# A change to a kernel

A Trainium2 kernel in raw Bass. Each change is traced through the code before it is run; then its result is given, and at the end why.

## The inputs

From the reference program:

~~~python
kernel_name = 'mk_gnn_resnorm_d1_gnn_r32_a475a3'
~~~

The reference program's inputs, by name, type and shape:

~~~text
x: float32 [3125, 128]
src: int32 [53125]
dst: int32 [53125]
edge_attr_64: float32 [53125, 64]
L0_gnn_eps: float32 [3]
L0_gnn_edge_W: float32 [3, 64, 128]
L0_gnn_edge_b: float32 [3, 128]
L0_gnn_W1: float32 [3, 128, 128]
L0_gnn_b1: float32 [3, 128]
L0_gnn_bn_g: float32 [3, 128]
L0_gnn_bn_b: float32 [3, 128]
L0_gnn_bn_mean: float32 [3, 128]
L0_gnn_bn_var: float32 [3, 128]
L0_gnn_W2: float32 [3, 128, 128]
L0_gnn_b2: float32 [3, 128]
L0_gnn_ln_g: float32 [128]
L0_gnn_ln_b: float32 [128]
~~~

## The kernel

This version passes the check below. Parts that the changes do not touch are left out, as marked.

~~~python
import concourse.bass as bass
from concourse import mybir
from contextlib import ExitStack
NODES, FEAT, EDGE_FEAT, LAYERS, EDGES = 3125, 128, 64, 3, 53125
EPS = 1e-5
P = 128
BANK_COLS = 512
QUAD = 4
BLOCK_QUADS = 4
BLOCK_TILES = QUAD * BLOCK_QUADS
BLOCK_EDGES = BLOCK_TILES * P
BODIES = -(-EDGES // (2 * BLOCK_EDGES))
# ... lines 13 to 16 left out
SORT_TILES = BODIES * BLOCK_TILES
LAYER_QUADS = BODIES * BLOCK_QUADS
# ... lines 19 to 23 left out
OVERLAP = BANK_COLS - NODE_TILE
GROUP = BANK_COLS // FEAT
# ... lines 26 to 30 left out
SLICE = NODES // SLICES
# ... lines 32 to 41 left out
SRT_COLS = LAYERS * FEAT + 2
# ... lines 43 to 46 left out
REL_BODY = 10
UNSORTED = (3, 7, 11)
SPREAD = {(body - BLOCK_QUADS + at // BLOCK_QUADS, at % BLOCK_QUADS): (body, n) for body in UNSORTED
# ... lines 50 to 63 left out
def served(j):
    return sum(body < j for body in UNSORTED)
# ... lines 66 to 80 left out
def build(nc, x, attr, src, dst, dst_first, tabs, edge_w, edge_b, vecs, w1, w2, b2, ln_g, ln_b, tables, srt, ep, relrow, kept, hotrow, out):
# ... lines 82 to 85 left out
    with ExitStack() as ctx:
        def sb(name, shape, dt=f32):
            return ctx.enter_context(nc.sbuf_tensor(name, shape, dt))
        def sem(name):
            return ctx.enter_context(nc.semaphore(name))
# ... lines 91 to 97 left out
        z_sum = sb("z_sum", [P, (NODE_TILES - 1) * NT + BANK_COLS])
# ... lines 99 to 113 left out
        eb_all = sb("eb_all", [P, LAYERS, FEAT])
# ... lines 115 to 122 left out
        zeros_b = sb("zeros_b", [1, BANK_COLS], bf16)
# ... lines 124 to 133 left out
        iota_i = first_use(BANK_COLS, i32)
        iota_f = sb("iota_f", [P, BANK_COLS])
# ... lines 136 to 155 left out
        meta_u = z_sum[:, 0:2 * SORT_TILES].rearrange("p (c d) -> p c d", d=2)
# ... lines 157 to 163 left out
        relc = z_sum[:, (NODE_TILES - 1) * NT + BANK_COLS - 2 * P:]
# ... lines 165 to 172 left out
        stage_s = region[:, 0:BLOCK_QUADS * QUAD * SRT_COLS].rearrange("p (q t c) -> p q t c", q=BLOCK_QUADS, t=QUAD)
# ... lines 174 to 196 left out
        ps = ctx.enter_context(nc.psum_tensor("ps", [P, 8 * BANK_COLS], f32))
        def bank(b, n=BANK_COLS):
            return ps[:, b * BANK_COLS:b * BANK_COLS + n]
# ... lines 200 to 203 left out
        def y_cols(h):
            return ps[0:NT, 7 * BANK_COLS + h * FEAT:7 * BANK_COLS + (h + 1) * FEAT]
        def rel_cols(b):
            return bank(b)[:, BANK_COLS - P:]
        def tail_zh(h, second):
            return bank(h)[:, second * P:second * P + NT]
        def tail_y(h):
            return ps[0:NT, h * BANK_COLS + 2 * P:h * BANK_COLS + 2 * P + FEAT]
# ... lines 212 to 223 left out
        wf_loaded = sem("wf_loaded")
        weights_loaded = sem("weights_loaded")
        attr_loaded = [sem(f"attr_loaded{n}") for n in range(ATTR_SLOTS)]
        ident_zero = sem("ident_zero")
        iota_made = sem("iota_made")
        consts_ready = sem("consts_ready")
        one_ready = sem("one_ready")
        ranks_filled = sem("ranks_filled")
        pos_ready = sem("pos_ready")
        misfit_ready = sem("misfit_ready")
        misfit_sum = sem("misfit_sum")
        flag_ready = sem("flag_ready")
        eps_ready = sem("eps_ready")
        bn_std_ready = sem("bn_std_ready")
        tables_ready = sem("tables_ready")
        es_filled = sem("es_filled")
        es_taken = sem("es_taken")
        scattered = [sem(f"scattered{n}") for n in range(BLOCK_QUADS)]
        stored_plain = [sem(f"stored_plain{n}") for n in range(BLOCK_QUADS)]
        ep_filled = sem("ep_filled")
        ep_taken = sem("ep_taken")
        ep_stored = [sem(f"ep_stored{n}") for n in range(2)]
        meta_loaded = sem("meta_loaded")
        relc_ready = sem("relc_ready")
        relT_filled = sem("relT_filled")
        relT_ready = sem("relT_ready")
        rel_stored = sem("rel_stored")
        hots_made = sem("hots_made")
        hots_stored = sem("hots_stored")
        hots_loaded = [sem(f"hots_loaded{n}") for n in range(BLOCK_QUADS)]
        relB_loaded = [[sem(f"relB_loaded{slot}{n}") for n in range(2)] for slot in range(2)]
        es_loaded = [sem(f"es_loaded{n}") for n in range(BLOCK_QUADS)]
        epl_loaded = [sem(f"epl_loaded{n}") for n in range(BLOCK_QUADS)]
        gathered = [sem(f"gathered{n}") for n in range(BLOCK_QUADS)]
# ... lines 258 to 309 left out
        g_used = sem("g_used")
        g_layer = sem("g_layer")
        g_step = sem("g_step")
        waits_passed = {name: sem(f"waits_passed_{name}") for name in ("sp", "pool", "act", "dve", "pe")}
        block = ctx.enter_context(nc.Block())
        def wait_alone(eng, name, semaphore, value):
            eng.wait_ge(semaphore, value)
            eng.sem_inc(waits_passed[name], 1)
        def one(array, l):
            return array[:, bass.ds(l, 1), :].rearrange("p a d -> p (a d)")
        def groups():
            return [slice(g * GROUP, min((g + 1) * GROUP, NODE_TILES)) for g in range(GROUPS)]
        def quad_at(l, j, q):
            return l * LAYER_QUADS + j * BLOCK_QUADS + q
        def rows_stored(eng, q, bodies):
            eng.wait_ge(scattered[q], (bodies - served(bodies)) * 16 * QUAD)
            if served(bodies):
                eng.wait_ge(stored_plain[q], served(bodies) * 16 * QUAD)
        def half_of(n, half):
            return 2 * n + half + 1
        def load_attr(eng, n):
            j, q, slot = n // BLOCK_QUADS, n % BLOCK_QUADS, n % ATTR_SLOTS
            eng.dma_start(attr_x[:, slot, :], attr[j * P:(j + 1) * P, q * QUAD * P:(q + 1) * QUAD * P]
                          ).then_inc(attr_loaded[slot], 16)
        def load_slices(eng, table, n, part):
            a, b = CHUNKS[n]
            some = slice(*TABLE_ROWS[part])
            eng.dma_start(xs[some, a * FEAT:b * FEAT].rearrange("p (k d) -> p k d", d=FEAT),
                          table[0:NODES, :].rearrange("(p k) d -> p k d", k=SLICES)[some, a:b, :]
                          ).then_inc(xs_loaded[n], 16)
        def sorted_quad(g, q):
            return srt[g * BLOCK_EDGES + q * QUAD * P:g * BLOCK_EDGES + (q + 1) * QUAD * P, :]
        @block.sync
        def _(sp):
            sp.dma_start(src_i[:, :], src).then_inc(src_loaded, 16)
            sp.dma_start(tab[:, :], tabs).then_inc(edges_loaded, 16)
            sp.dma_start(dst_i[:, :], dst).then_inc(edges_loaded, 16)
            sp.dma_start(first_i[:, :], dst_first).then_inc(edges_loaded, 16)
            for n in range(ATTR_SLOTS):
                load_attr(sp, n)
            def store_unsorted(j, q):
                sp.wait_ge(es_taken, half_of(j * BLOCK_QUADS + q + 1, 1))
                for t in range(QUAD):
                    at = j * BLOCK_EDGES + (q * QUAD + t) * P
                    sp.dma_start(srt[at:at + P, :], stage_s[:, q, t, :]).then_inc(stored_plain[q], 16)
            def staged(j, q):
                n = j * BLOCK_QUADS + q
                sp.wait_ge(es_filled, half_of(n, 1))
                sp.wait_ge(ep_filled, half_of(n, 1))
                if n + ATTR_SLOTS < LAYER_QUADS:
                    load_attr(sp, n + ATTR_SLOTS)
                if j in UNSORTED:
                    store_unsorted(j, q)
                sp.wait_ge(ep_taken, half_of(n + 1, 1))
                sp.dma_start(ep[j * P:(j + 1) * P, :].rearrange("p (l c) -> p l c", l=LAYERS)
                             [:, :, q * QUAD * FEAT:(q + 1) * QUAD * FEAT],
                             stage_p[:, q % 2, :].rearrange("p (l c) -> p l c", l=LAYERS)
                             ).then_inc(ep_stored[q % 2], 16)
            def load_meta(g):
                for q in range(BLOCK_QUADS):
                    rows_stored(sp, q, g + 1)
# ... lines 371 to 377 left out
            def store_rel(piece):
                tiles = min(SORT_TILES - piece * P, P)
                sp.wait_ge(relT_ready, piece + 1)
                sp.dma_start(relrow[piece * P:piece * P + tiles, :], relT[0:tiles, piece, :]).then_inc(rel_stored, 16)
            def load_rel(j, h):
# ... lines 383 to 386 left out
                sp.dma_start(relB[:, j % 2, h, :], relrow[at:at + HALF, :].rearrange("t e -> (t e)").unsqueeze(0)
                             .to_broadcast([P, HALF * P])).then_inc(relB_loaded[j % 2][h], 16)
            def load_sorted(v, q):
                l, j = divmod(v, BODIES)
# ... lines 391 to 393 left out
            def load_other(v, q):
                l, j = divmod(v, BODIES)
# ... lines 396 to 404 left out
            def load_scatter(v, q):
                l, j = divmod(v, BODIES)
# ... lines 407 to 437 left out
            with sp.If(general == 0):
                for j in range(BODIES):
                    for q in range(BLOCK_QUADS):
# ... lines 441 to 443 left out
                        if q == 1 and j == REL_BODY:
# ... lines 445 to 449 left out
                    if j == REL_BODY:
# ... lines 451 to 453 left out
                sp.wait_ge(ep_stored[0], 16 * (LAYER_QUADS // 2 + 1))
                for q in range(3):
                    load_sorted(0, q)
                sp.wait_ge(ep_stored[1], 16 * (LAYER_QUADS // 2 + 1))
# ... lines 458 to 462 left out
                for v in range(1, VISITS):
                    l, j = divmod(v, BODIES)
                    for q in range(BLOCK_QUADS):
# ... lines 466 to 477 left out
                        if l >= 1 and j == 0 and q == 1:
                            sp.wait_ge(table_early, 16 * EARLY_NODES * l)
                            sp.wait_ge(g_filled, l * LAYER_QUADS + BLOCK_QUADS)
# ... lines 481 to 523 left out
        def _(pool):
            nc.gpsimd.iota(iota_i[:, :], pattern=[[1, BANK_COLS]], base=0, channel_multiplier=0).then_inc(iota_made, 1)
# ... lines 526 to 528 left out
            nc.gpsimd.iota(bank_i[:, :, :].rearrange("p (i h) k -> p i h k", h=2),
                           pattern=[[0, BODIES], [BANK_COLS, 2], [0, BLOCK_QUADS + 1]],
                           base=BLOCK_QUADS * BANK_COLS, channel_multiplier=0).then_inc(iota_made, 1)
            nc.gpsimd.memset(ident[:, :], 0.0).then_inc(ident_zero, 1)
            pool.wait_ge(ident_zero, 1)
            nc.gpsimd.affine_select(out=ident[:, :], in_=ident[:, :], compare_op=ALU.not_equal, fill=1.0,
                                    base=0, pattern=[[-1, P]], channel_multiplier=1).then_inc(iota_made, 1)
            def gather(l, source, j, q):
                for t in range(QUAD):
                    c = (2 * j + 1) * BLOCK_TILES + q * QUAD + t
                    pool.indirect_dma_start(
                        rows[:, q, t * FEAT:(t + 1) * FEAT], None, source,
                        bass.IndirectOffsetOnAxis(ap=src_i[:, c:c + 1], axis=0),
                    ).then_inc(gathered[q], 16)
            def gather_s(l, source, j, q):
                at = UNSORTED.index(j)
                if at >= 1:
                    pool.wait_ge(s_added, quad_at(l, UNSORTED[at - 1], q) + BLOCK_QUADS + 1)
                elif l >= 1:
                    pool.wait_ge(s_added, quad_at(l - 1, UNSORTED[-1], q) + BLOCK_QUADS + 1)
                elif q == 0:
                    pool.wait_ge(ep_taken, half_of(LAYER_QUADS, 1))
                    pool.wait_ge(es_taken, half_of(LAYER_QUADS, 1))
                for t in range(QUAD):
                    c = 2 * j * BLOCK_TILES + q * QUAD + t
                    pool.indirect_dma_start(
                        rows_s[q][:, t * FEAT:(t + 1) * FEAT], None, source,
                        bass.IndirectOffsetOnAxis(ap=src_i[:, c:c + 1], axis=0),
                    ).then_inc(gathered_s[q], 16)
            pool.wait_ge(src_loaded, 16)
            for q in range(BLOCK_QUADS):
                gather(0, x, 0, q)
            pool.wait_ge(flag_ready, 1)
            general = pool.value_load(flag[0:1, 0:1])
            with pool.If(general == 0):
                for j in range(BODIES):
                    for n, (a, _) in enumerate(RANK_GROUPS):
                        if j == a:
                            pool.wait_ge(pos_ready, n + 1)
                    for q in range(0 if j in UNSORTED else BLOCK_QUADS):
                        for t in range(QUAD):
                            if t % 2 == 0:
                                pool.wait_ge(es_taken, half_of(j * BLOCK_QUADS + q + 1, t // 2))
                            c = j * BLOCK_TILES + q * QUAD + t
                            pool.indirect_dma_start(
                                srt, bass.IndirectOffsetOnAxis(ap=pos_i[:, c:c + 1], axis=0),
                                stage_s[:, q, t, :], None).then_inc(scattered[q], 16)
                for l, source in enumerate([x] + tables):
                    if l >= 1:
                        pool.wait_ge(table_early, 16 * EARLY_NODES * l)
                        pool.wait_ge(table_ready, 16 * (NODE_TILES - EARLY_NODES) * l)
                    for j in range(BODIES):
                        for q in range(BLOCK_QUADS):
                            if l + j >= 1:
                                pool.wait_ge(p_added, (l * BODIES + j) * BLOCK_QUADS + q - BLOCK_QUADS + 1)
                                gather(l, source, j, q)
                            if (j, q) in SPREAD:
                                gather_s(l, source, *SPREAD[j, q])
            with pool.Else():
                for q in range(BLOCK_QUADS):
                    pool.wait_ge(gathered[q], 16 * QUAD)
# ... lines 590 to 601 left out
        def _(act):
            act.dma_start(wf[:, :], edge_w.rearrange("p l d -> p (l d)")).then_inc(wf_loaded, 16)
            act.dma_start(we[:, :, :], edge_w[0:EDGE_FEAT, :, :]).then_inc(weights_loaded, 16)
            for to, of in ((eb_all, edge_b), (vec, vecs), (w1_all, w1), (w2_all, w2), (b2_rows, b2)):
# ... lines 606 to 617 left out
            def staged(j, q):
                n = j * BLOCK_QUADS + q
                if j >= 1:
                    rows_stored(act, q, j)
                c = j * BLOCK_TILES + q * QUAD
                nc.scalar.activation(stage_s[:, q, :, LAYERS * FEAT:LAYERS * FEAT + 2], meta_u[:, c:c + QUAD, :],
                                     ACT.Copy)
                for half in range(2):
                    tiles = slice(2 * half, 2 * half + 2)
                    act.wait_ge(es_filled, half_of(n, half))
                    nc.scalar.activation(stage_s[:, q, tiles, 0:LAYERS * FEAT],
                                         ps[:, 0:QUAD * BANK_COLS].rearrange("p (t c) -> p t c", t=QUAD)
                                         [:, tiles, 0:LAYERS * FEAT], ACT.Copy).then_inc(es_taken, 1)
            def relu_s(l, j, q):
                act.wait_ge(s_added, l * LAYER_QUADS + j * BLOCK_QUADS + (q + BLOCK_QUADS + 1))
                nc.scalar.activation(terms[:, q, :], terms[:, q, :], ACT.Relu).then_inc(s_relu, 1)
            def relu_p(l, j, q):
                act.wait_ge(p_added, l * LAYER_QUADS + j * BLOCK_QUADS + (q + 1))
                nc.scalar.activation(terms[:, BLOCK_QUADS + q, :], terms[:, BLOCK_QUADS + q, :],
                                     ACT.Relu).then_inc(p_relu, 1)
            def widen(l, j, q):
                packed = hots[:, q, :].bitcast(f8)
                wait_alone(act, "act", hots_loaded[q], (l * BODIES + (j + 1)) * 16)
                wait_alone(act, "act", s_done, l * LAYER_QUADS + j * BLOCK_QUADS + (q + BLOCK_QUADS - 1))
                nc.scalar.activation(hot_s[:, q % 2, :], packed[:, 0:QUAD * SORT_WINDOW], ACT.Copy).then_inc(hs_ready, 1)
                wait_alone(act, "act", p_done, l * LAYER_QUADS + j * BLOCK_QUADS + (q + BLOCK_QUADS - 1))
# ... lines 644 to 648 left out
            def last_hots(j, h):
# ... lines 650 to 653 left out
                else:
                    for q in range(BLOCK_QUADS):
                        rows_stored(act, q, BODIES)
# ... lines 657 to 687 left out
            def body(l, j, nodes, last=False, final=False, builds=False):
# ... lines 689 to 705 left out
                    last_hots(j + 1, 1)
                if nodes:
                    deviation(l, *a, b[0])
                    deviation(l, *b, b[0])
                if not last:
                    relus(l, j + 1, 0)
                if nodes and final:
                    final_deviation(*a)
                    final_deviation(*b)
                elif nodes:
                    features(l, *a, stored)
                    features(l, *b, stored)
            with act.If(general == 0):
                for j in range(BODIES):
# ... lines 720 to 726 stand in the diff
                    nc.scalar.activation(w1_cur[:, :], one(w1_all, l), ACT.Copy).then_inc(w1_ready, 1)
                    relus(l, 0, 0)
                    if l == 0:
                        for j in range(BODIES - 1):
                            body(l, j, j >= 2, builds=True)
                    else:
                        with act.Fori(0, 2) as j:
                            body(l, j, False)
                        with act.Fori(2, BODIES - 1) as j:
                            body(l, j, True, final=final)
                    body(l, BODIES - 1, True, last=True, final=final)
                    first = NODE_TILES - TAIL
                    for h in range(TAIL):
                        hidden(l, first + h, h, first + h, tail_zh)
# ... lines 741 to 791 left out
                                          ).then_inc(table_ready, 16)
                    act.sem_inc(g_step, 1)
                for g, ts in enumerate(groups()):
                    act.wait_ge(last_var, g + 1)
                    nc.scalar.activation(std[:, ts], mean_var[:, ts, 1], ACT.Sqrt, bias=eps_col[0:NT, :]).then_inc(last_std, 1)
        @block.vector
        def _(dve):
            done = [0]
            def step(ins):
                done[0] += 1
                ins.then_inc(dve_step, 1)
                dve.wait_ge(dve_step, done[0])
            nc.vector.memset(eps_col[:, :], EPS).then_inc(eps_ready, 1)
            nc.vector.memset(ones[:, :], 1.0)
            nc.vector.memset(zeros_b[:, :], 0.0)
            nc.vector.memset(b2_split[:, :, :], 0.0)
            step(nc.vector.memset(ones_b[:, :], 1.0))
            for semaphore, value in ((es_taken, 2), (ep_taken, 2), (ep_stored[0], 16), (ep_stored[1], 16),
                                     (g_filled, BLOCK_QUADS), (s_added, BLOCK_QUADS), (s_done, BLOCK_QUADS),
                                     (p_done, BLOCK_QUADS), (gg_taken, BLOCK_QUADS), (g_used, 1)):
                dve.sem_inc(semaphore, value)
            for words in scan:
                nc.vector.memset(words[:, :, 0:SCAN_PAD + 1], 0.0)
            dve.wait_ge(src_loaded, 16)
            dve.wait_ge(iota_made, 5)
            sources = meta_u[:, :, 0]
            nc.vector.tensor_copy(part_f[:, :], part_i[:, :])
            nc.vector.tensor_copy(iota_f[:, :], iota_i[:, :])
            step(nc.vector.tensor_copy(sources.rearrange("p (j t) -> p j t", t=BLOCK_TILES), even_blocks(src_i[:, :])))
            nc.vector.tensor_scalar(tri[:, :], iota_f[:, 0:P], part_f[:, :], None, ALU.is_gt)
            step(nc.vector.tensor_scalar(bucket[:, :], sources, 1.0 / SLICES, -0.48, ALU.mult, ALU.add))
            step(nc.vector.tensor_scalar(bucket[:, :], bucket[:, :], MAGIC, None, ALU.add))
            step(nc.vector.tensor_scalar(bucket[:, :], bucket[:, :], MAGIC, None, ALU.subtract))
            step(nc.vector.scalar_tensor_tensor(bucket[:, :], bucket[:, :], -float(SLICES), sources, ALU.mult, ALU.add))
            some_slices = [P, BODIES, QUAD, SLICES]
            for q in range(BLOCK_QUADS):
                tiles = slice(q * QUAD, (q + 1) * QUAD)
                nc.vector.tensor_tensor(
                    one_s.rearrange("p (g t) s -> p g t s", t=BLOCK_TILES)[:, :, tiles, :],
                    iota_f[:, 0:SLICES].unsqueeze(1).unsqueeze(1).to_broadcast(some_slices),
                    bucket[:, :].rearrange("p (g t) -> p g t", t=BLOCK_TILES)[:, :, tiles].unsqueeze(3)
                    .to_broadcast(some_slices), ALU.is_equal).then_inc(one_ready, 1)
# ... lines 834 to 837 left out
            step(nc.vector.tensor_tensor(col_f[:, :], first_f[:, 0:EDGE_TILES:QUAD], base_i[:, :], ALU.add))
            cols_by_block = col_f[:, :].rearrange("p (j two k) -> p j two k", two=2, k=BLOCK_QUADS)
            nc.vector.tensor_copy(meta_u[:, :, 1].rearrange("p (j t) -> p j t", t=BLOCK_TILES), even_blocks(dst_rel[:, :]))
# ... lines 841 to 846 left out
            def same(a, b, part):
                n = b - a
                shape = [P, n, BLOCK_TILES, BLOCK_TILES]
# ... lines 850 to 852 left out
                if part == 0:
                    step(nc.vector.tensor_tensor(equal, of.unsqueeze(3).to_broadcast(shape),
                                                 of.unsqueeze(2).to_broadcast(shape), ALU.is_equal))
                elif part == 1:
                    step(nc.vector.tensor_tensor(equal, equal, mask.unsqueeze(1).to_broadcast(shape), ALU.mult))
                else:
                    step(nc.vector.tensor_reduce(rank[:, a * BLOCK_TILES:b * BLOCK_TILES],
                                                 scratch[:, 0:n * 256].rearrange("p (c u) -> p c u", u=BLOCK_TILES),
                                                 AX.X, ALU.add))
            def places(a, b, part):
                n = (b - a) * BLOCK_TILES
                picked = scratch[:, 0:n * SLICES]
                columns = slice(a * BLOCK_TILES, b * BLOCK_TILES)
                if part == 0:
                    step(nc.vector.tensor_tensor(
                        picked.rearrange("p (g t s) -> p g t s", t=BLOCK_TILES, s=SLICES),
                        one_s[:, a * BLOCK_TILES:b * BLOCK_TILES, :].rearrange("p (g t) s -> p g t s", t=BLOCK_TILES),
                        starts[:, a:b, :].unsqueeze(2).to_broadcast([P, b - a, BLOCK_TILES, SLICES]), ALU.mult))
                elif part == 1:
                    step(nc.vector.tensor_reduce(pos_f[:, columns], picked.rearrange("p (c s) -> p c s", s=SLICES),
                                                 AX.X, ALU.add))
                elif part == 2:
                    step(nc.vector.tensor_tensor(pos_f[:, columns], pos_f[:, columns], rank[:, columns], ALU.add))
# ... lines 876 to 880 left out
            for n in range(5):
                of, to, back = scan[n % 2], scan[1 - n % 2], SCAN_PAD - 2 ** n
                step(nc.vector.tensor_tensor(to[:, :, SCAN_PAD:], of[:, :, SCAN_PAD:], of[:, :, back:back + SLICES], ALU.add))
            counted = scan[1][:, :, SCAN_PAD:]
            nc.vector.tensor_tensor(starts[:, :, :], bank(0, BODIES * SLICES).rearrange("p (g s) -> p g s", s=SLICES),
                                    tab[:, C_BASE:C_BASE + BODIES].unsqueeze(2).to_broadcast([P, BODIES, SLICES]), ALU.add)
            step(nc.vector.tensor_tensor(margin[:, :, :], counted, tab[:, C_LOW:C_LOW + SLICES].unsqueeze(1)
                                         .to_broadcast([P, BODIES, SLICES]), ALU.subtract))
            step(nc.vector.tensor_reduce(ends[:, 6:7], margin[:, :, :], AX.XY, ALU.min))
            step(nc.vector.tensor_tensor(margin[:, :, 1:SLICES], counted[:, :, 1:SLICES],
                                         tab[:, C_HIGH:C_HIGH + SLICES - 1].unsqueeze(1)
                                         .to_broadcast([P, BODIES, SLICES - 1]), ALU.subtract))
            step(nc.vector.tensor_reduce(ends[:, 7:8], margin[:, :, 1:SLICES], AX.XY, ALU.max))
            for n, (limit, compare) in enumerate((
                    (SORT_WINDOW, ALU.is_ge), (WINDOW, ALU.is_ge), (0, ALU.is_lt), (BANK_COLS - SORT_WINDOW, ALU.is_gt),
                    (BANK_COLS - WINDOW, ALU.is_gt), (0, ALU.is_lt), (0, ALU.is_lt), (0, ALU.is_gt))):
                ins = nc.vector.tensor_scalar(misfits[:, n:n + 1], ends[:, n:n + 1], float(limit), None, compare)
            step(ins)
            nc.vector.tensor_reduce(misfit[:, :], misfits[:, :], AX.X, ALU.add).then_inc(misfit_ready, 1)
            step(nc.vector.tensor_tensor(starts[:, :, :], starts[:, :, :], counted, ALU.add))
            dve.wait_ge(misfit_sum, 1)
            nc.vector.tensor_copy(flag[:, :], ps[0:1, 2 * BANK_COLS:2 * BANK_COLS + 1]).then_inc(flag_ready, 1)
            dve.wait_ge(flag_ready, 1)
            general = dve.value_load(flag[0:1, 0:1])
            def columns_of_windows():
                step(nc.vector.tensor_copy(bank_f[:, :, :], bank_i[:, :, :]))
                step(nc.vector.tensor_tensor(bank_f[:, :, 0:BLOCK_QUADS], bank_f[:, :, 0:BLOCK_QUADS],
                                             col_f[:, :].rearrange("p (b k) -> p b k", k=BLOCK_QUADS), ALU.add))
# ... lines 909 to 911 left out
            def normalisation():
# ... lines 913 to 918 left out
                step(nc.vector.tensor_tensor(bn_bias[:, :], bn_bias[:, :], vec[:, :, 2], ALU.add))
                step(nc.vector.tensor_scalar(eps1[:, :], vec[:, :, 5], 1.0, None, ALU.add))
            def bias_part(n):
                left = b2_rows if n == 0 else b2_rest
                step(nc.vector.tensor_copy(b2_part[:, :, :], left[:, :, :]))
                step(nc.vector.scalar_tensor_tensor(b2_split[:, :, :], b2_part[:, :, :], ident[0:B2_PARTS, n:n + 1],
                                                    b2_split[:, :, :], ALU.mult, ALU.add))
                step(nc.vector.tensor_tensor(b2_rest[:, :, :], left[:, :, :], b2_part[:, :, :], ALU.subtract))
            def staged(n):
                shape = [P, 2, LAYERS, FEAT]
                dve.wait_ge(ep_stored[n % 2], 16 * (n // 2 + 1))
                for half in range(2):
                    tiles = slice(2 * half, 2 * half + 2)
                    dve.wait_ge(ep_filled, half_of(n, half))
                    nc.vector.tensor_tensor(
                        stage_p[:, n % 2, :].rearrange("p (l t d) -> p t l d", l=LAYERS, t=QUAD)[:, tiles],
# ... lines 935 to 940 stand in the diff
                        dve.wait_ge(hots_stored, 16 * g)
                    dve.wait_ge(meta_loaded, 16 * (g + 1))
                for at, window, relative in (
                        (0, SORT_WINDOW, meta_s[:, g * BLOCK_TILES:(g + 1) * BLOCK_TILES, 1]),
                        (QUAD * SORT_WINDOW, WINDOW,
                         dst_rel[:, (2 * g + 1) * BLOCK_TILES:(2 * g + 2) * BLOCK_TILES])):
                    shape = [P, stop - first, QUAD, window]
                    made = hot_stage[:, first:stop, at // 2:(at + QUAD * window) // 2].bitcast(f8)
                    ins = nc.vector.tensor_tensor(
                        made.rearrange("p q (t w) -> p q t w", w=window),
                        iota_f[:, 0:window].unsqueeze(1).unsqueeze(1).to_broadcast(shape),
                        relative.rearrange("p (q t) -> p q t", t=QUAD)[:, first:stop, :].unsqueeze(3).to_broadcast(shape),
                        ALU.is_equal, saturate=False)
                if stop == BLOCK_QUADS:
# ... lines 955 to 961 left out
            def split_x(l, chunks=range(len(CHUNKS)), steps=range(3)):
                def columns(n):
                    a, b = CHUNKS[n]
                    return slice(a * FEAT, b * FEAT), (b - a) * FEAT
                def biased(n):
                    dve.wait_ge(xs_loaded[n], (l + 1) * (16 * len(TABLE_ROWS)))
                    c, width = columns(n)
                    shape = [SLICE, width // FEAT, FEAT]
                    blocks = xs[0:SLICE, c].rearrange("p (k d) -> p k d", d=FEAT)
                    nc.vector.tensor_tensor(blocks, blocks, eb_all[0:SLICE, bass.ds(l, 1), :].to_broadcast(shape),
                                            ALU.add).then_inc(x_biased, 1)
# ... lines 973 to 989 left out
            def build_hots(j, h, first=0, stop=SPANS):
                if first == 0:
# ... lines 992 to 995 left out
                    elif j == 1:
                        for q in range(BLOCK_QUADS):
                            rows_stored(dve, q, BODIES)
# ... lines 999 to 1006 left out
                elif stop == SPANS - 1:
                    ins.then_inc(hot_here[j % 2][h], 8)
            def quad(l, j, q):
                return l * LAYER_QUADS + j * BLOCK_QUADS + q
            def add_s(l, j, q):
                dve.wait_ge(es_loaded[q], (l * BODIES + (j + 1)) * 16)
                if j in UNSORTED:
                    dve.wait_ge(gathered_s[q], (l * len(UNSORTED) + served(j) + 1) * (16 * QUAD))
                else:
                    dve.wait_ge(g_filled, quad(l, j, q) + (BLOCK_QUADS + 1))
                of = rows_s[q] if j in UNSORTED else bank(q)
                nc.vector.tensor_tensor(terms[:, q, :], of, terms[:, q, :], ALU.add).then_inc(s_added, 1)
            def add_p(l, j, q):
# ... lines 1020 to 1022 left out
                nc.vector.tensor_tensor(mine, rows[:, q, :], mine, ALU.add).then_inc(p_added, 1)
            def flush(l, j, h, first=False):
# ... lines 1025 to 1028 left out
                if first:
                    nc.vector.tensor_copy(z_sum[:, 0:BANK_COLS], z_bank(h)).then_inc(z_summed, 1)
                else:
                    nc.vector.tensor_tensor(z_sum[:, bass.ds(s * NT, OVERLAP)], z_sum[:, bass.ds(s * NT, OVERLAP)],
                                            z_bank(h)[:, 0:OVERLAP], ALU.add)
# ... lines 1034 to 1037 left out
            def node_sum(l, t, h, upto, tail=False, zh=zh_cols):
                dve.wait_ge(z_summed, l * BLOCKS + (min(t + 2, BLOCKS) if tail else t + 2))
                dve.wait_ge(xT_ready, node(l, upto))
                nc.vector.tensor_tensor(zT[:, h, :], zh(h, 0), z_sum[:, bass.ds((t + 1) * NT, NT)],
                                        ALU.add).then_inc(z_ready, 1)
# ... lines 1043 to 1047 left out
            def node_norm(l, t, h, upto, y=y_cols):
# ... lines 1049 to 1054 left out
                nc.vector.scalar_tensor_tensor(norm[:, h, :], norm[:, h, :], rstd[:, h:h + 1], b_rows[0:NT, :],
                                               ALU.mult, ALU.add).then_inc(norm_ready, 1)
            def final_sum(t, h, loaded, slot):
                dve.wait_ge(x_first_loaded[slot], loaded)
                dve.wait_ge(norm_ready, node(LAYERS - 1, t))
                nc.vector.scalar_tensor_tensor(one(x_cur, t), norm[:, h, :], 0.0, x_first[:, slot, h % 2, :],
                                               ALU.max, ALU.add).then_inc(fin_added, 1)
# ... lines 1062 to 1072 left out
            def body(l, j, flushes, nodes, builds, last=False, final=None, visit=None):
                a, b = (j * 2 - 4, 0), (j * 2 - 3, 1)
                def turn(q):
# ... lines 1076 to 1078 left out
                    elif not last:
# ... lines 1080 to 1109 left out
                    node_stats(l, *b, b[0])
                if builds and not last:
                    build_hots(j + 1, 1, 2, SPANS - 1)
                if nodes:
                    node_norm(l, *a, b[0])
                    node_norm(l, *b, b[0])
                if nodes and final:
                    slot, loaded = visit
                    final_sum(*a, loaded, slot)
                    final_sum(*b, loaded, slot)
            before_branch = done[0]
            with dve.If(general == 0):
                dve.wait_ge(weights_loaded, 16 * 8)
                for part in range(3):
                    same(*RANK_GROUPS[0], part)
# ... lines 1125 to 1130 stand in the diff
                            same(*RANK_GROUPS[group], n - start)
                        elif start + 3 <= n < start + RANK_STEPS:
                            places(*RANK_GROUPS[group], n - start - 3)
                    if n == 8:
                        columns_of_windows()
                        normalisation()
                    if 9 <= n < 9 + B2_PARTS:
                        bias_part(n - 9)
                    g, piece = divmod(n - 2 - 2 * BLOCK_QUADS, BLOCK_QUADS)
                    if g >= 0 and piece < 3:
                        hots_of(g, (0, 1, 3)[piece], (1, 3, 4)[piece])
                        if (g + 1) * BLOCK_TILES == P and piece == 0:
                            turn_rel(0)
                    if SPLIT_FROM <= n < SPLIT_FROM + 3 * len(CHUNKS):
                        split_x(0, [(n - SPLIT_FROM) // 3], [(n - SPLIT_FROM) % 3])
# ... lines 1146 to 1153 left out
                dve.wait_ge(ep_taken, half_of(LAYER_QUADS, 1))
# ... lines 1155 to 1204 left out
            with dve.Else():
# ... lines 1206 to 1211 left out
                with dve.Fori(0, LAYERS) as l:
                    with dve.Fori(0, BLOCKS) as b:
                        for k in range(BLOCK_QUADS):
# ... lines 1215 to 1217 left out
                            nc.vector.tensor_tensor(g_pre[:, k % 2, :], bank(7), rows[:, k, :],
                                                    ALU.add).then_inc(gg_taken, 1)
                            for j in range(QUAD):
                                for g in range(GROUPS):
                                    dve.wait_ge(g_used, (q * QUAD + j) * GROUPS + (g + 1))
                                    nc.vector.tensor_scalar(
                                        onehot_all, iota_f[:, 0:GROUP_COLS], float(g * GROUP_COLS),
                                        dst_f[:, bass.ds(b * BLOCK_TILES + (k * QUAD + j), 1)],
                                        ALU.add, ALU.is_equal).then_inc(g_hot, 1)
                    at = l * 6
                    dve.wait_ge(g_step, at + 4)
                    for g, ts in enumerate(groups()):
                        for t in range(ts.start, ts.stop):
                            c = g * BANK_COLS + (t - ts.start) * FEAT
                            ins = nc.vector.bn_stats(stats[:, t, :], ps[0:NT, c:c + FEAT])
# ... lines 1233 to 1239 left out
                    for g, ts in enumerate(groups()):
                        for t in range(ts.start, ts.stop):
                            c = g * BANK_COLS + (t - ts.start) * FEAT
                            ins = nc.vector.scalar_tensor_tensor(
                                result[:, t, :], ps[0:NT, c:c + FEAT], mean_var[:, t, 0:1], g_rows[0:NT, :],
# ... lines 1245 to 1248 left out
                    for t in range(NODE_TILES):
                        ins = nc.vector.scalar_tensor_tensor(
                            result[:, t, :], result[:, t, :], rstd[:, t:t + 1], b_rows[0:NT, :], ALU.mult, ALU.add)
# ... lines 1252 to 1259 left out
                def last_stats(ts):
                    ending(nc.vector.tensor_tensor(x_in[:, ts, :], x_in[:, ts, :], x_cur[:, ts, :], ALU.add))
# ... lines 1262 to 1280 left out
        def _(pe):
            for t in range(BLOCK_TILES):
                if t % QUAD == 0:
                    pe.wait_ge(one_ready, t // QUAD + 1)
                for b, weights in enumerate((tri, ones_b)):
                    ins = nc.tensor.matmul(bank(b, BODIES * SLICES).rearrange("p (g s) -> p g s", s=SLICES), weights[:, :],
                                           one_s[:, t::BLOCK_TILES, :], start=t == 0, stop=t == BLOCK_TILES - 1,
                                           skip_group_check=True)
            ins.then_inc(ranks_filled, 1)
            pe.wait_ge(misfit_ready, 1)
            nc.tensor.matmul(ps[0:1, 2 * BANK_COLS:2 * BANK_COLS + 1], misfit[:, :], ones[:, :], start=True,
                             stop=True).then_inc(misfit_sum, 1)
            pe.wait_ge(flag_ready, 1)
            general = pe.value_load(flag[0:1, 0:1])
            def staged(j, q):
                n, width = j * BLOCK_QUADS + q, LAYERS * FEAT
                slot = n % ATTR_SLOTS
                pe.wait_ge(attr_loaded[slot], (n // ATTR_SLOTS + 1) * 16)
                for half in range(2):
                    pe.wait_ge(es_taken, half_of(n, half))
                    pe.wait_ge(ep_taken, half_of(n, half))
                    for t in range(2 * half, 2 * half + 2):
                        cut = slice(t * P, (t + 1) * P)
                        of_s = nc.tensor.matmul(bank(t, width), attr_x[0:EDGE_FEAT, slot, cut], wf[0:EDGE_FEAT, :],
                                                start=True, stop=True, skip_group_check=True)
                        of_p = nc.tensor.matmul(bank(BLOCK_QUADS + t, width), attr_x[EDGE_FEAT:P, slot, cut],
                                                wf[EDGE_FEAT:P, :], start=True, stop=True, skip_group_check=True)
                    of_s.then_inc(es_filled, 1)
                    of_p.then_inc(ep_filled, 1)
            def gather(l, j, q):
                if j in UNSORTED:
                    return
                v, h = l * BODIES + j, q // 2
                pe.wait_ge(hot_here[v % 2][h], (v // 2 + 1) * 16)
                if j == 0:
                    pe.wait_ge(x_split, l * len(CHUNKS) + CHUNK_OF_QUAD[q] + 1)
                pe.wait_ge(s_added, v * BLOCK_QUADS + q + 1)
                for t in range(q * QUAD, (q + 1) * QUAD):
# ... lines 1319 to 1325 left out
                ins.then_inc(g_filled, 1 + BLOCK_QUADS if q == BLOCK_QUADS - 1 and j + 1 in UNSORTED else 1)
            def cleared(l, b):
                pe.wait_ge(flushed, l * BLOCKS + b + 1)
            def scatter_s(l, j, q, col):
# ... lines 1330 to 1332 left out
                for t in range(QUAD):
                    ins = nc.tensor.matmul(ps[:, bass.ds(col, SORT_WINDOW)], terms[:, q, t * FEAT:(t + 1) * FEAT],
# ... lines 1335 to 1337 left out
            def scatter_p(l, j, q, col):
# ... lines 1339 to 1341 left out
                for t in range(QUAD):
                    ins = nc.tensor.matmul(ps[:, bass.ds(col, WINDOW)],
# ... lines 1344 to 1366 left out
            def body(l, j):
# ... lines 1368 to 1370 left out
                def column(k):
                    return nc.values_load_multi_w_load_instructions(
                        col_i[0:1, j, k:k + 1],
                        engines=[mybir.EngineType.PE], min_val=0,
                        max_val=(BLOCK_QUADS + 2) * BANK_COLS - (WINDOW if k else SORT_WINDOW))[1][0]
# ... lines 1376 to 1401 left out
                else:
                    pe.wait_ge(s_added, (l + 1) * LAYER_QUADS + BLOCK_QUADS)
                    for h in range(TAIL):
                        transposed(l, first + h, h, tail_zh)
                scatter_s(l, j, 3, col)
                scatter_p(l, j, 3, column(4))
                if l == 0 and j == 1:
                    turn_rel(1, 7)
                if last:
                    for h in range(TAIL):
                        hidden(l, first + h, h, first + h, tail_zh)
                    for h in range(TAIL):
                        output(l, first + h, h, first + h, tail_y)
            with pe.If(general == 0):
                pe.wait_ge(wf_loaded, 16)
                for j in range(BODIES):
                    if j == REL_BODY:
                        pe.wait_ge(es_taken, half_of(REL_BODY * BLOCK_QUADS, 1))
                        turn_rel(0, 3)
                        pe.wait_ge(relT_ready, 1)
                    for q in range(BLOCK_QUADS):
                        staged(j, q)
                pe.wait_ge(es_taken, half_of(LAYER_QUADS, 1))
                for l in range(LAYERS):
                    gather(l, 0, 0)
                    gather(l, 0, 1)
                    if l == 0:
                        pe.wait_ge(tables_ready, 1)
                        pe.wait_ge(ep_taken, half_of(LAYER_QUADS, 1))
                    for j in range(BODIES):
                        body(l, j)
            with pe.Else():
                pe.wait_ge(tables_ready, 1)
                with pe.Fori(0, LAYERS) as l:
                    pe.wait_ge(x_eps_ready, l + 1)
                    for g, ts in enumerate(groups()):
                        for t in range(ts.start, ts.stop):
                            c = g * BANK_COLS + (t - ts.start) * NT
                            nc.tensor.matmul(ps[:, c:c + NT], result[:, t, :], ident[0:NT, 0:NT],
                                             start=t == ts.start, stop=False, skip_group_check=True)
# ... lines 1442 to 1472 left out
                    for g, ts in enumerate(groups()):
                        n = ts.stop - ts.start
                        nc.tensor.matmul(ps[0:NT, g * BANK_COLS:g * BANK_COLS + n * FEAT], ones_b[0:B2_PARTS, 0:NT],
                                         b2_split[:, bass.ds(l, 1), :].to_broadcast([B2_PARTS, n, FEAT]),
                                         start=True, stop=False, skip_group_check=True)
                        for t in range(ts.start, ts.stop):
                            c = g * BANK_COLS + (t - ts.start) * FEAT
                            ins = nc.tensor.matmul(ps[0:NT, c:c + FEAT], hT_all[:, t * NT:(t + 1) * NT], one(w2_all, l),
                                                   start=False, stop=t == ts.stop - 1, skip_group_check=True)
                    ins.then_inc(g_step, 1)
def kernel(**inputs):
# ... lines 1484 to 1486 left out
    def pad(a, n, value=0):
        a = np.asarray(a)
        filled = np.full((n,) + a.shape[1:], value, a.dtype)
        filled[:a.shape[0]] = a
        return filled
    def rows(name, n):
        a = np.asarray(inputs[name])
        return np.ascontiguousarray(np.broadcast_to(a[None], (n,) + a.shape))
# ... lines 1495 to 1521 left out
    args = [nc.dram_tensor(k, v.shape, mybir.dt.from_np(v.dtype), kind="ExternalInput").ap() for k, v in arrays.items()]
    tables = [nc.dram_tensor(f"table{n}_dram", (NODES_PAD, FEAT), mybir.dt.float32, kind="Internal").ap()
              for n in range(LAYERS - 1)]
    srt, ep, relrow, kept, hotrow = [nc.dram_tensor(name, shape, dt, kind="Internal").ap() for name, shape, dt in (
# ... lines 1526 to 1534 left out
~~~

## The check

Each version is built for the chip and then run in the instruction-level simulator with its race detector on. The run must end, and the outputs must be finite and agree with the reference within bounds. A version can fail by a data race, a semaphore race, a deadlock, NaN or inf, wrong values, a read of memory that it has not written, or a refusal by the build. The simulator fills memory that was never written with NaN and refuses most reads of bytes that still belong to an earlier tile. The race detector takes semaphore waits and drains, with what follows from them, as order. Queue order serves between TensorE's matmuls and transposes, except in the row-tile case below; on another engine it does not order a compute instruction's write after an earlier compute instruction's read, whatever the distance. It also counts as data races, when nothing orders them, two engines on one PSUM bank and 32-partition quadrant, reads included; two matmuls from different row tiles of one tiling mode into one bank and quadrant; and two Pool instructions in which different Q7 cores both read or both write the same 16 partitions, the cores being counted from each operand's start partition. A wait on an engine's compute instruction covers its earlier compute instructions. Most reads of SBUF or PSUM bytes last written under another tensor's name are refused, padding included.

## Change 1, to the kernel above

~~~diff
--- before.py
+++ after.py
@@ -720,7 +720,7 @@
                     if j == REL_BODY:
                         act.wait_ge(relT_filled, 1)
                         nc.scalar.activation(relT[:, 0, :], rel_cols(3), ACT.Copy).then_inc(relT_ready, 1)
-                    for q in range(BLOCK_QUADS):
+                    for q in range(0 if j in UNSORTED else BLOCK_QUADS):
                         staged(j, q)
                 def layer(l, final):
                     wait_alone(act, "act", x_ready, (l + 1) * NODE_TILES)
@@ -935,6 +935,20 @@
                         ps[:, BLOCK_QUADS * BANK_COLS:8 * BANK_COLS].rearrange("p (t c) -> p t c", t=QUAD)
                         [:, tiles, 0:LAYERS * FEAT].rearrange("p t (l d) -> p t l d", l=LAYERS),
                         eb_all[:, :, :].unsqueeze(1).to_broadcast(shape), ALU.add).then_inc(ep_taken, 1)
+            def staged_rows(n):
+                j, q = divmod(n, BLOCK_QUADS)
+                shape = [P, 2, LAYERS, FEAT]
+                c = j * BLOCK_TILES + q * QUAD
+                rows_stored(dve, q, j)
+                nc.vector.tensor_copy(stage_s[:, q, :, LAYERS * FEAT:LAYERS * FEAT + 2], meta_u[:, c:c + QUAD, :])
+                for half in range(2):
+                    tiles = slice(2 * half, 2 * half + 2)
+                    dve.wait_ge(es_filled, half_of(n, half))
+                    nc.vector.tensor_tensor(
+                        stage_s[:, q, tiles, 0:LAYERS * FEAT].rearrange("p t (l d) -> p t l d", l=LAYERS),
+                        ps[:, 0:QUAD * BANK_COLS].rearrange("p (t c) -> p t c", t=QUAD)
+                        [:, tiles, 0:LAYERS * FEAT].rearrange("p t (l d) -> p t l d", l=LAYERS),
+                        eb_all[:, :, :].unsqueeze(1).to_broadcast(shape), ALU.add).then_inc(es_taken, 1)
             def hots_of(g, first=0, stop=BLOCK_QUADS):
                 if first == 0:
                     if g >= 1:
@@ -1125,6 +1139,8 @@
                 for part in range(4):
                     places(*RANK_GROUPS[0], part)
                 for n in range(LAYER_QUADS):
+                    if n // BLOCK_QUADS in UNSORTED:
+                        staged_rows(n)
                     staged(n)
                     for start, group in RANKS_FROM.items():
                         if start <= n < start + 3:
~~~

### Trace

1. Diff, hunk by hunk.
 - ACT prologue: `for q in range(0 if j in UNSORTED else BLOCK_QUADS)` drops ACT's `staged(j, q)` for bodies 3, 7 and 11. These are quads n = 12–15, 28–31 and 44–47. It removes their `stage_s` writes, their reads of PSUM banks 0–3 and their `es_taken` increments.
 - New DVE helper `staged_rows(n)`: waits `rows_stored(dve, q, j)`, copies two columns of `meta_u` into `stage_s`, then per half waits `es_filled`, adds `eb_all` to banks 0–1 or 2–3, writes `stage_s` and increments `es_taken`.
 - DVE main loop: `staged_rows(n)` runs before `staged(n)` for those n.

2. Work removed from ACT. ACT's `staged` gave `es_taken` +2 per quad, and so does `staged_rows`, one per half. The total stays at 2 + 2·LAYER_QUADS, so final waits such as `half_of(LAYER_QUADS, 1)` can still be reached. ACT also loses its `rows_stored(act, q, j)` wait in these bodies. At body 4 it waits again, with `(4 - served(4)) * 64` = 192 on `scattered[q]` and 64 on `stored_plain[q]`, which covers the reuse of `stage_s`. The counts balance.

3. Operands of the new DVE instructions. The add has one PSUM input, `ps[:, 0:QUAD * BANK_COLS]`, and one SBUF input, `eb_all`. The Trainium skill's PSUM page allows VectorE one tensor input from PSUM. All operands start at partition 0, so no quadrant mismatch arises. The shape is [128, 2, 3, 128], the same form as the `stage_p` add. `meta_u` is a view of `z_sum`, and its two columns are written by DVE before the branch, each followed by later completed steps. `eb_all` comes by DMA, and `dve.wait_ge(weights_loaded, 16 * 8)` stands ahead of the loop. Nothing is read unwritten here.

4. Values: does adding `eb_all` count the bias twice? Sorted bodies get it through `biased(n)`, which adds `eb_all` to `xs`. Unsorted bodies take `rows_s[q]`, gathered from `source`, which is `x` or a table, and `add_s` adds only `terms`. `relu_s` adds no bias. The P side gathers from the same `source` and adds the bias in `stage_p`. One bias in the unsorted S rows is therefore what the formula shape asks for. No wrong value follows from this place.

5. Does DVE's new `rows_stored` wait deadlock? For n = 12 it needs `scattered[0] >= 192`, the scatters of bodies 0–2. Pool needs `pos_ready` for their rank groups and `es_taken` through n = 8 for q = 0. The ranks are made by DVE itself, those of `RANK_GROUPS[0]` before the loop and the later groups' in iterations set by `RANKS_FROM`, whose lines are left out. In the old code ACT's n = 12 already needed those scatters, and DVE could not pass `ep_filled` 27 of n = 13 before ACT took n = 12's first half. The new demand is therefore about one iteration earlier. The printed lines show no cycle.

6. The counting of `es_taken`. DVE first adds 2. PE waits `es_taken >= half_of(n, half)` = 2n + half + 1 before refilling a pair of banks. With a single taker in order, that value means the same half of quad n-1 has been taken. The question: does this hold when the taker changes from ACT (n = 11) to DVE (n = 12)?
 - PE, n = 12 half 0: waits `es_taken >= 25` = 2 + 23, which means n = 11 half 0 is taken. ACT's n = 11 half 1, the 24th increment, may still be outstanding.
 - PE then fills banks 0–1 and brings `es_filled` to 25.
 - DVE, `staged_rows(12)`: waits `es_filled >= half_of(12, 0)` = 25, reads banks 0–1 and increments `es_taken`.
 - PE, n = 12 half 1: waits `es_taken >= 26` = 2 + 24. Either ACT's n = 11 half 1 or DVE's n = 12 half 0 can supply the 24th increment.

7. Does another wait order ACT's n = 11 half 1 before DVE's increment?
 - DVE's `rows_stored(dve, 0, 3)` covers only quads with q = 0, so n = 0, 4 and 8. It does not cover n = 11, which is q = 3.
 - DVE's preceding `staged(11)` waits `ep_filled` and `ep_stored`. SP issues the stores behind `es_filled`, `ep_filled` and `ep_taken`. None of these follows ACT's read of banks 2–3.
 - PE's extra wait, `ep_taken >= 26`, is met by DVE's own `staged(11)`, not by ACT.
 - `hots_of` at n = 11 has n - 2 - 8 = 1, so g = 0 and piece 1, and `if first == 0` with its waits is skipped. At n = 10 the `meta_loaded` wait concerns body 0.
 - `es_filled` 24, which releases ACT, is a start condition and not a completion of its read.
 The two increments, from two engines, are not ordered by any printed line.

8. What an early match does. With 26 reached by DVE, PE starts `bank(2)` and `bank(3)` for n = 12 while ACT may still be reading them for n = 11. That is a PSUM overwrite, and the Trainium skill's PSUM page makes such a same-bank access by two engines a collision. Pool is exposed as well: the scatter of body 2, q = 3, t = 2 waits `half_of(12, 1)` = 26 and could read `stage_s` tiles that ACT has not finished. These data races are downstream of the ambiguous wait.

9. The change back, DVE n = 15 to ACT n = 16. ACT waits `es_filled >= 33`. PE reaches that after `es_taken >= 33` = 2 + 31, that is n = 15 half 0. ACT's `rows_stored(act, 0, 4)` needs `stored_plain[0]`, which covers n = 12 only. ACT's n = 16 half 0 and DVE's n = 15 half 1 are therefore unordered, and PE's wait for 34 has two possible suppliers. SP's `store_unsorted(3, 3)` also waits `half_of(16, 1)` = 34 and has the same fault. Inside body 3, n = 13 to 15, DVE is the only taker. Bodies 7 and 11 repeat the handovers.

10. Other uses: the wait at `REL_BODY`, `half_of(40, 1)` = 82, falls inside ACT bodies 8–10, away from a handover. The `stage_s` meta copy precedes DVE's own increment, so a sound `es_taken` would have covered it.

11. Weighing. The bias, operands and totals hold, and the deadlock question shows no cycle. The fault is that `es_taken` now has two unordered producers at each change of taker, so PE's wait for 26, Pool's at 26 and SP's at 34 can be met by different increments. That ambiguity lies in the order relation itself and does not depend on which engine is faster. The resulting bank and `stage_s` races are its consequence and need an early match. The forecast is a semaphore race, with a data race as the second possibility.

Verdict before the run: it fails with a semaphore race (chance of passing: 7 in 100).

### Result

The version failed with a semaphore race.

~~~text
SemaphoreRace: DVE (I-7531) increments semaphore 125:es_taken from 26 to 27 and is not ordered after Pool (I-2054)'s wait for it >= 26, which can be met by Activation (I-5204) (incremented it to 26) and also by this update: on hardware the wait may pass after either.
~~~

## Trying a fix

Step 6 found it: Activation's 26 is n = 11's second half, DVE's 27 `staged_rows(12)`'s first, and Pool waits for 26. Each taker needs a wait for all earlier increments before its first. Step 9's return handover, and both at bodies 7 and 11, need the same.

~~~diff
--- before.py
+++ after.py
@@ -620,4 +620,6 @@
                 if j >= 1:
                     rows_stored(act, q, j)
+                    if q == 0 and j - 1 in UNSORTED:
+                        act.wait_ge(es_taken, half_of(n, 1))
                 c = j * BLOCK_TILES + q * QUAD
                 nc.scalar.activation(stage_s[:, q, :, LAYERS * FEAT:LAYERS * FEAT + 2], meta_u[:, c:c + QUAD, :],
@@ -941,4 +943,6 @@
                 c = j * BLOCK_TILES + q * QUAD
                 rows_stored(dve, q, j)
+                if q == 0:
+                    dve.wait_ge(es_taken, half_of(n, 1))
                 nc.vector.tensor_copy(stage_s[:, q, :, LAYERS * FEAT:LAYERS * FEAT + 2], meta_u[:, c:c + QUAD, :])
                 for half in range(2):
~~~

DVE waits for 26 before its 27, and Activation for 34 before its 35, so every uncounted increment follows the counted ones; later bodies match. Totals stay the same. Each new wait counts only takes already under way, so it closes no cycle by itself. Remaining risks are the `rows_stored` demand of `staged_rows` against the left-out rank schedule, which could deadlock, and a bias added for unsorted rows in a left-out line. Chance of passing: 77 in 100.

The patched version passed the check.

The run confirms that order between the takers removes the race and that the left-out rank schedule brings no deadlock; the patched version was not run on a chip. The DVE wait cures the fault; it gives up DVE's take of the first half of n = 12 beside ACT's last of n = 11. The bias risk rests on left-out lines, and the run shows only that the values stay within the bounds. The Activation hunk, tested only together, is surplus: "Step 9's return handover" needs nothing, since PE waits `ep_taken` 33. "Takes already under way" is false: when ACT reaches its wait for 34, DVE's takes of n = 13 to 15 may not have begun.

## Why change 1 failed

The deciding rule is for a wait for at least a count: an increment that it did not count and that could meet it too must be ordered after the wait or after the increments that it counted. Before the change ACT alone incremented `es_taken` after the seed, in order. After it, DVE's 27 is ordered neither after Pool's wait for 26 nor after ACT's 26.

A chip could be harmed (not run): Pool could scatter `stage_s` tiles that ACT has not written, and PE could overwrite banks 2 and 3 under ACT's read, a collision by the Trainium skill's PSUM page.

The trace in hindsight. The forecast was right. Steps 6 and 7 decided it, and step 8 names the message's Pool wait for 26.

Step 9 is false in "n = 16 half 0 and DVE's n = 15 half 1 are therefore unordered". PE waits `ep_taken` 33 = 2 + 31 before filling n = 16 half 0; that count comes from DVE's `staged(15)` half 0, issued after both halves of `staged_rows(15)`. PE's fill then releases ACT, so the return handover is ordered. Its claims about the waits for 34 (PE's "two possible suppliers", SP's "same fault") fall with it.

Step 11's "at each change of taker" and its "SP's at 34" are false: only the ACT-to-DVE changes are open.

Step 5 rested partly on left-out `RANKS_FROM` lines; the patched version's run settles its deadlock doubt in the simulator.

To carry over. When part of a counted semaphore's increments moves to another engine, check at each handover, in both directions, whether some other wait orders the new producer's increments after the old producer's last one, or after each wait that counts the old one's and that they could meet too. If neither holds, two remedies are to make the new producer wait for the old one's full count first, or to give each producer its own count.
